# Reordering the split output-projection unit: product 5 moves ahead of product 4 for pair 2, with the shared partial sum parked in SBUF

A Trainium2 kernel in raw Bass, reviewed for correctness before it was run.

## The reference

~~~python
import numpy as np
import jax
import jax.numpy as jnp
def _softmax(x, axis=-1):
    return jax.nn.softmax(x, axis=axis)
def _gelu(x):
    return jax.nn.gelu(x, approximate=True)
def _silu(x):
    return jax.nn.silu(x)
def _sigmoid(x):
    return jax.nn.sigmoid(x)
def _layernorm(x, axis=-1, eps=1e-05):
    m = jnp.mean(x, axis=axis, keepdims=True)
    v = jnp.var(x, axis=axis, keepdims=True)
    return (x - m) / jnp.sqrt(v + eps)
def _scatter_add(tgt, idx, src, axis=0):
    return tgt.at[idx].add(src)
def _segment_sum(src, seg, n):
    return jax.ops.segment_sum(src, seg, n)
kernel_name = 'mk_adaln_attn_ffn_d1_seqx_r4_269f49'
def setup_inputs(seed: int=0):
    np.random.seed(seed)
    _w = jnp.asarray
    def _rec_inputs():
        import jax
        import jax.numpy as jnp
        _rk = jax.random.key(seed)
        x = -7.109e-05 + 0.9999 * jax.random.normal(jax.random.fold_in(_rk, 1), (32, 64, 1024), jnp.float32)
        _lenS = 64 - jax.random.randint(jax.random.fold_in(_rk, 7), (32,), 0, max(1, 64 // 4) + 1, jnp.int32)
        _lenS2 = 64 - jax.random.randint(jax.random.fold_in(_rk, 8), (32,), 0, max(1, 64 // 4) + 1, jnp.int32)
        itok_B_0_15 = jax.random.randint(jax.random.fold_in(_rk, 11), (32,), 0, 16, jnp.int32)
        itok_B_1_7 = jax.random.randint(jax.random.fold_in(_rk, 12), (32,), 1, 8, jnp.int32)
        return (x, itok_B_0_15, itok_B_1_7)
    x, itok_B_0_15, itok_B_1_7 = _rec_inputs()
    def _L0_cond_setup():
        import jax, jax.numpy as jnp
        import numpy as np
        NUM_CONDITIONS = 16
        IN_CH = 64
        OUT_CH = 64
        B = 64
        T = 1024
        key = jax.random.key(seed)
        k_x, k_w, k_c = jax.random.split(key, 3)
        x = jax.random.normal(k_x, (B, IN_CH, T), dtype=jnp.float32)
        bound = float(np.sqrt(6.0 / IN_CH))
        weights = jax.random.uniform(k_w, (NUM_CONDITIONS, IN_CH, OUT_CH), dtype=jnp.float32, minval=-bound, maxval=bound)
        condition = jax.random.randint(k_c, (B,), 0, NUM_CONDITIONS, dtype=jnp.int64)
        return {'x': x, 'weights': weights, 'condition': condition}
    _L0_cond_all = _L0_cond_setup()
    _L0_cond_in = {k: v for k, v in _L0_cond_all.items() if k in ('weights',)}
    del _L0_cond_all
    def _L0_attn_setup():
        import jax, jax.numpy as jnp
        import numpy as np
        import math
        B, S, DM = (1, 512, 1024)
        H, HKV, HD = (32, 8, 128)
        EPS = 1e-06
        NEG_INF = -1e+30
        def _alibi_slopes(n_heads: int) -> np.ndarray:
            start = 2 ** (-2 ** (-(math.log2(n_heads) - 3)))
            return np.array([start * start ** i for i in range(n_heads)], dtype=np.float32)
        def _rmsnorm(t, w):
            tf = t.astype(jnp.float32)
            inv = jax.lax.rsqrt(jnp.mean(tf * tf, axis=-1, keepdims=True) + EPS)
            return (tf * inv * w).astype(t.dtype)
        key = jax.random.key(seed)
        ks = jax.random.split(key, 5)
        std = 0.02
        return {'x': jax.random.normal(ks[0], (B, S, DM), dtype=jnp.float32), 'Wq': jax.random.normal(ks[1], (H * HD, DM), dtype=jnp.float32) * std, 'Wk': jax.random.normal(ks[2], (HKV * HD, DM), dtype=jnp.float32) * std, 'Wv': jax.random.normal(ks[3], (HKV * HD, DM), dtype=jnp.float32) * std, 'Wo': jax.random.normal(ks[4], (H * HD, DM), dtype=jnp.float32).T * (std / math.sqrt(2 * 32)), 'q_norm_w': jnp.ones((HD,), dtype=jnp.float32), 'k_norm_w': jnp.ones((HD,), dtype=jnp.float32)}
    _L0_attn_all = _L0_attn_setup()
    _L0_attn_in = {k: v for k, v in _L0_attn_all.items() if k in ('Wq', 'Wk', 'Wv', 'Wo', 'q_norm_w', 'k_norm_w')}
    del _L0_attn_all
    def _L0_cond2_setup():
        import jax, jax.numpy as jnp
        import numpy as np
        B, S, D_IN, D_OUT = (4, 512, 1024, 1024)
        N_ADAPTERS, MAX_RANK = (8, 16)
        key = jax.random.key(seed)
        ks = jax.random.split(key, 7)
        x = jax.random.normal(ks[0], (B, S, D_IN), dtype=jnp.float32)
        weight = jax.random.normal(ks[1], (D_OUT, D_IN), dtype=jnp.float32) * (1.0 / np.sqrt(D_IN))
        bias = jax.random.normal(ks[2], (D_OUT,), dtype=jnp.float32) * 0.01
        lora_a_weights = jax.random.normal(ks[3], (N_ADAPTERS, MAX_RANK, D_IN), dtype=jnp.float32) * (1.0 / np.sqrt(D_IN))
        lora_b_weights = jax.random.normal(ks[4], (N_ADAPTERS, D_OUT, MAX_RANK), dtype=jnp.float32) * 0.02
        scaling_factors = jax.random.uniform(ks[5], (N_ADAPTERS,), dtype=jnp.float32, minval=0.5, maxval=2.0)
        adapter_id = jax.random.randint(ks[6], (B,), 0, N_ADAPTERS, dtype=jnp.int64)
        return {'x': x, 'weight': weight, 'bias': bias, 'lora_a_weights': lora_a_weights, 'lora_b_weights': lora_b_weights, 'scaling_factors': scaling_factors, 'adapter_id': adapter_id}
    _L0_cond2_all = _L0_cond2_setup()
    _L0_cond2_in = {k: v for k, v in _L0_cond2_all.items() if k in ('weight', 'bias', 'lora_a_weights', 'lora_b_weights', 'scaling_factors')}
    del _L0_cond2_all
    def _L0_ffn_setup():
        import math
        import jax, jax.numpy as jnp
        import numpy as np
        SCALING = 16.0 / 32.0
        def real_fourier_orthogonal_multiply(c):
            n = c.shape[-1]
            sqrt_n = math.sqrt(n)
            pair_scale = math.sqrt(n / 2.0)
            max_f = (n - 1) // 2
            work = c.astype(jnp.float32)
            dc = (work[..., 0] * sqrt_n)[..., None].astype(jnp.complex64)
            cos = work[..., 1:1 + 2 * max_f:2] * pair_scale
            sin = work[..., 2:2 + 2 * max_f:2] * pair_scale
            mid = (cos - 1j * sin).astype(jnp.complex64)
            parts = [dc, mid]
            if n % 2 == 0:
                parts.append((work[..., -1] * sqrt_n)[..., None].astype(jnp.complex64))
            spectrum = jnp.concatenate(parts, axis=-1)
            return jnp.fft.irfft(spectrum, n=n, axis=-1).astype(c.dtype)
        key = jax.random.key(seed)
        ks = jax.random.split(key, 9)
        B, S, D_in, D_out, R0, R1, E = (4, 512, 1024, 1024, 32, 8, 3)
        x = jax.random.normal(ks[0], (B, S, D_in), dtype=jnp.float32)
        W_base = jax.random.normal(ks[1], (D_out, D_in), dtype=jnp.float32) * 0.02
        b_base = jax.random.normal(ks[2], (D_out,), dtype=jnp.float32) * 0.02
        enc0 = jax.random.normal(ks[3], (R0, D_in), dtype=jnp.float32) * 0.02
        enc1 = jax.random.normal(ks[4], (R1, D_in), dtype=jnp.float32) * 0.02
        coefs0 = jax.random.normal(ks[5], (E, D_out, R0), dtype=jnp.float32) * 0.02
        coefs1 = jax.random.normal(ks[6], (E, D_out, R1), dtype=jnp.float32) * 0.02
        mask0 = jax.random.randint(ks[7], (E, D_out, R0), 0, 2).astype(bool)
        mask1 = jax.random.randint(ks[8], (E, D_out, R1), 0, 2).astype(bool)
        return dict(x=x, W_base=W_base, b_base=b_base, enc0=enc0, enc1=enc1, coefs0=coefs0, coefs1=coefs1, mask0=mask0, mask1=mask1)
    _L0_ffn_all = _L0_ffn_setup()
    _L0_ffn_in = {k: v for k, v in _L0_ffn_all.items() if k in ('W_base', 'b_base', 'enc0', 'enc1', 'coefs0', 'coefs1', 'mask0', 'mask1')}
    del _L0_ffn_all
    return {'x': x, 'itok_B_0_15': itok_B_0_15, 'itok_B_1_7': itok_B_1_7, 'L0_cond_weights': _L0_cond_in['weights'], 'L0_attn_Wq': _L0_attn_in['Wq'], 'L0_attn_Wk': _L0_attn_in['Wk'], 'L0_attn_Wv': _L0_attn_in['Wv'], 'L0_attn_Wo': _L0_attn_in['Wo'], 'L0_attn_q_norm_w': _L0_attn_in['q_norm_w'], 'L0_attn_k_norm_w': _L0_attn_in['k_norm_w'], 'L0_cond2_weight': _L0_cond2_in['weight'], 'L0_cond2_bias': _L0_cond2_in['bias'], 'L0_cond2_lora_a_weights': _L0_cond2_in['lora_a_weights'], 'L0_cond2_lora_b_weights': _L0_cond2_in['lora_b_weights'], 'L0_cond2_scaling_factors': _L0_cond2_in['scaling_factors'], 'L0_ffn_W_base': _L0_ffn_in['W_base'], 'L0_ffn_b_base': _L0_ffn_in['b_base'], 'L0_ffn_enc0': _L0_ffn_in['enc0'], 'L0_ffn_enc1': _L0_ffn_in['enc1'], 'L0_ffn_coefs0': _L0_ffn_in['coefs0'], 'L0_ffn_coefs1': _L0_ffn_in['coefs1'], 'L0_ffn_mask0': _L0_ffn_in['mask0'], 'L0_ffn_mask1': _L0_ffn_in['mask1']}
def reference(x, itok_B_0_15, itok_B_1_7, L0_cond_weights, L0_attn_Wq, L0_attn_Wk, L0_attn_Wv, L0_attn_Wo, L0_attn_q_norm_w, L0_attn_k_norm_w, L0_cond2_weight, L0_cond2_bias, L0_cond2_lora_a_weights, L0_cond2_lora_b_weights, L0_cond2_scaling_factors, L0_ffn_W_base, L0_ffn_b_base, L0_ffn_enc0, L0_ffn_enc1, L0_ffn_coefs0, L0_ffn_coefs1, L0_ffn_mask0, L0_ffn_mask1):
    import jax
    import jax.numpy as jnp
    def _L0_cond_ref(x, weights, condition):
        import jax, jax.numpy as jnp
        import numpy as np
        NUM_CONDITIONS = 16
        IN_CH = 64
        OUT_CH = 64
        B = 64
        T = 1024
        W = weights[condition]
        return jnp.einsum('bct,bcd->bdt', x, W)
    def _L0_attn_ref(x, Wq, Wk, Wv, Wo, q_norm_w, k_norm_w):
        import jax, jax.numpy as jnp
        import numpy as np
        import math
        B, S, DM = (1, 512, 1024)
        H, HKV, HD = (32, 8, 128)
        EPS = 1e-06
        NEG_INF = -1e+30
        def _alibi_slopes(n_heads: int) -> np.ndarray:
            start = 2 ** (-2 ** (-(math.log2(n_heads) - 3)))
            return np.array([start * start ** i for i in range(n_heads)], dtype=np.float32)
        def _rmsnorm(t, w):
            tf = t.astype(jnp.float32)
            inv = jax.lax.rsqrt(jnp.mean(tf * tf, axis=-1, keepdims=True) + EPS)
            return (tf * inv * w).astype(t.dtype)
        b, s, _ = x.shape
        G = H // HKV
        q = (x @ Wq.T).reshape(b, s, H, HD).transpose(0, 2, 1, 3)
        k = (x @ Wk.T).reshape(b, s, HKV, HD).transpose(0, 2, 1, 3)
        v = (x @ Wv.T).reshape(b, s, HKV, HD).transpose(0, 2, 1, 3)
        q = _rmsnorm(q, q_norm_w)
        k = _rmsnorm(k, k_norm_w)
        qg = q.reshape(b, HKV, G, s, HD)
        scores = jnp.einsum('bkgqd,bksd->bkgqs', qg, k) / math.sqrt(HD)
        slopes = jnp.asarray(_alibi_slopes(H)).reshape(HKV, G)
        pos = jnp.arange(s, dtype=jnp.float32)
        rel = pos[None, :] - pos[:, None]
        bias = jnp.where(rel > 0, NEG_INF, slopes[:, :, None, None] * rel)
        attn = jax.nn.softmax(scores + bias[None], axis=-1)
        out = jnp.einsum('bkgqs,bksd->bkgqd', attn, v)
        out = out.reshape(b, H, s, HD).transpose(0, 2, 1, 3).reshape(b, s, H * HD)
        return out @ Wo.T
    def _L0_cond2_ref(x, weight, bias, lora_a_weights, lora_b_weights, scaling_factors, adapter_id):
        import jax, jax.numpy as jnp
        import numpy as np
        B, S, D_IN, D_OUT = (4, 512, 1024, 1024)
        N_ADAPTERS, MAX_RANK = (8, 16)
        base = jnp.einsum('bsi,oi->bso', x, weight) + bias
        a_sel = lora_a_weights[adapter_id]
        b_sel = lora_b_weights[adapter_id]
        scale = scaling_factors[adapter_id]
        low = jnp.einsum('bsi,bri->bsr', x, a_sel)
        delta = jnp.einsum('bsr,bor->bso', low, b_sel)
        return base + scale[:, None, None] * delta
    def _L0_ffn_ref(x, W_base, b_base, enc0, enc1, coefs0, coefs1, mask0, mask1):
        import math
        import jax, jax.numpy as jnp
        import numpy as np
        SCALING = 16.0 / 32.0
        def real_fourier_orthogonal_multiply(c):
            n = c.shape[-1]
            sqrt_n = math.sqrt(n)
            pair_scale = math.sqrt(n / 2.0)
            max_f = (n - 1) // 2
            work = c.astype(jnp.float32)
            dc = (work[..., 0] * sqrt_n)[..., None].astype(jnp.complex64)
            cos = work[..., 1:1 + 2 * max_f:2] * pair_scale
            sin = work[..., 2:2 + 2 * max_f:2] * pair_scale
            mid = (cos - 1j * sin).astype(jnp.complex64)
            parts = [dc, mid]
            if n % 2 == 0:
                parts.append((work[..., -1] * sqrt_n)[..., None].astype(jnp.complex64))
            spectrum = jnp.concatenate(parts, axis=-1)
            return jnp.fft.irfft(spectrum, n=n, axis=-1).astype(c.dtype)
        base = jnp.einsum('bsd,od->bso', x, W_base) + b_base
        e0 = jnp.einsum('bsd,rd->bsr', x, enc0)
        e1 = jnp.einsum('bsd,rd->bsr', x, enc1)
        w0 = coefs0 * mask0.astype(coefs0.dtype)
        w1 = coefs1 * mask1.astype(coefs1.dtype)
        decoded = jnp.einsum('bsr,eor->ebso', e0, w0) + jnp.einsum('bsr,eor->ebso', e1, w1)
        transformed = real_fourier_orthogonal_multiply(decoded)
        update = transformed.sum(axis=0)
        return base + update * SCALING
    x = x + _L0_attn_ref(_L0_cond_ref(x, L0_cond_weights, itok_B_0_15), L0_attn_Wq, L0_attn_Wk, L0_attn_Wv, L0_attn_Wo, L0_attn_q_norm_w, L0_attn_k_norm_w)
    x = x + _L0_ffn_ref(_L0_cond2_ref(x, L0_cond2_weight, L0_cond2_bias, L0_cond2_lora_a_weights, L0_cond2_lora_b_weights, L0_cond2_scaling_factors, itok_B_1_7), L0_ffn_W_base, L0_ffn_b_base, L0_ffn_enc0, L0_ffn_enc1, L0_ffn_coefs0, L0_ffn_coefs1, L0_ffn_mask0, L0_ffn_mask1)
    return x
_drawn_inputs = setup_inputs
def setup_inputs(seed=0):
    import zlib
    import numpy as np
    out = dict(_drawn_inputs(seed))
    spreads = {'L0_attn_q_norm_w': (1.0, 0.6), 'L0_attn_k_norm_w': (1.0, 0.6)}
    factors = {'L0_cond2_bias': 8.0,
     'L0_cond2_scaling_factors': 2.895,
     'L0_ffn_b_base': 3.555,
     'L0_ffn_enc1': 2.692,
     'L0_ffn_coefs1': 2.682}
    for name, (base, spread) in spreads.items():
        noise = np.random.default_rng([zlib.crc32(name.encode()), seed]).standard_normal(out[name].shape)
        drawn = base * np.exp(spread * noise) if base else spread * noise
        out[name] = jnp.asarray(drawn.astype(out[name].dtype))
    for name, factor in factors.items():
        out[name] = (out[name] * factor).astype(out[name].dtype)
    return out
~~~

## The kernel before

This version passed the check below.

Parts that the change does not touch are left out, as marked.

~~~python
from collections import Counter
from contextlib import ExitStack
import math
import numpy as np
import concourse.bass as bass
from concourse import mybir
F32 = mybir.dt.float32
F32R = mybir.dt.float32r
I32 = mybir.dt.int32
U8 = mybir.dt.uint8
ALU = mybir.AluOpType
ACT = mybir.ActivationFunctionType
AXIS = mybir.AxisListType
P = 128
BATCH, SEQ, DM = 32, 64, 1024
KT = DM // P
HEADS, KV_HEADS, HD = 32, 8, 128
GROUP = HEADS // KV_HEADS
TOKENS = BATCH * SEQ
BLOCK = 512
TILES = BLOCK // P
BLOCKS = TOKENS // BLOCK
BPT = P // SEQ
WIDE = 512
UNIT_CHUNKS = 4
CHUNK = 1024
RAWS = 4
SBUF_START, SBUF_END = 16512, 229368
SLOTS = 6
MAINS = 4
ADAPTERS, RANK = 8, 16
EXPERTS, ENC = 3, 40
W40 = KT * ENC
COEF = EXPERTS * W40
EPS = 1e-6
SCALING = 16.0 / 32.0
AT = dict(square=0.15, mean=1.3, scale=1.7,
          tq=2.8, tq_hi=3.4, tq_lo=3.9,
          s=4.8, s_add=5.5, s_exp=6.3, s_norm=6.4,
          tp=7.9, tp_hi=8, tp_lo=8.6,
          v=10, v_hi=10.7, v_lo=11.3,
          add=1.6,
          mix_split=7.4, mix=9.8, reload=5.1,
          x1=2.2, low=4.0, out=0.6,
          w_hi=0.3, w_lo=0.9)
OPS = (("11", "11", "a"), ("s3", "t3", "d"), ("12", "21", "a"), ("s2", "t2", "b"),
       ("s1", "t1", "e"), ("22", "t4", "b"), ("s4", "22", "e"))
QUADS = {"11": 0, "21": 1, "12": 2, "22": 3}
LEFT = {"11": 0, "s3": 1, "12": 2, "s2": 1, "s1": 0, "22": 3, "s4": 2}
A_SLOTS = 3
SUM_AT = {"t1": 1, "t2": 3, "t3": 0, "t4": 2}
LEFT_AT = (dict(s3=-9, s2=-3, s1=2.6, s4=6.6, op=(-8, -6, -2, 4.4, 8.4, 12.4, 16.4)),
           dict(s3=-9, s2=-1, s1=2.6, s4=6.6, op=(-7.6, -3.6, 0.4, 4.4, 8.4, 12.4, 16.4)))
QUARTERS = 4
PART_OF = [(n + 2) % TILES for n in range(KT + 1)]
def units():
    out = []
    for blk in range(BLOCKS):
        out += [("kv", blk, 0), ("q", blk, 0), ("q", blk, 1), ("kv", blk, 1), ("o", blk, 0),
                ("q", blk, 2), ("q", blk, 3), ("kv", blk, 2), ("o", blk, 1),
                ("q", blk, 4), ("q", blk, 5), ("kv", blk, 3), ("o", blk, 2),
                ("q", blk, 6), ("q", blk, 7), ("p", blk, 2), ("o", blk, 3),
                ("f", blk, 0), ("f", blk, 1)]
    return out
def ops_of(unit):
    kind, blk, pair = unit
    if kind == "p":
        return range(4, len(OPS))
    return range(4 if pair == 2 else len(OPS))
def tiles_of(blk):
    return (0, 1, 2, 3) if blk % 2 == 0 else (2, 3, 0, 1)
def is_o(unit):
    return unit[0] in ("o", "p")
def steps_of(unit):
    return len(ops_of(unit)) if is_o(unit) else TILES
def chunks_of(unit):
    return 2 * len(ops_of(unit)) if is_o(unit) else UNIT_CHUNKS
class Plan:
    def __init__(self):
        self.stages, self.count, self.number = [], Counter(), {}
        self.quarter, self.side = 0, {}
        self.emptied = {}
        self.bank = {"qt": None, "s": None, "pt": None, "pv": None}
        self.mains, self.main_of, self.main_before, self.main_left = 0, {}, {}, [None] * MAINS
        self.held = set()
        self.raw_of, self.raw_taken = {}, {}
        self.raws, self.raws_used = 0, RAWS + 2
        self.buffer = [None] * (RAWS + 2)
    def add(self, stage, *key):
        self.count[stage] += 1
        self.number[stage, key] = self.count[stage]
        self.stages.append((stage, key))
    def fill(self, bank, stage, key, emptied_by):
# ... lines 94 to 106 left out
    def load(self, what, taken_by):
# ... lines 108 to 112 left out
        self.add(f"raw{i}", what)
    def later(self, delay, work):
        self.at(self.quarter, delay, work)
    def at(self, base, delay, work):
        self.side.setdefault(base + delay, []).append(work)
    def tick(self):
        self.quarter += 1
        while self.side and min(self.side) <= self.quarter:
            for work in self.side.pop(min(self.side)):
                work()
class Order(Plan):
    def __init__(self):
# ... lines 125 to 133 left out
        self.heads_left, self.heads_before = ("fx_store", ()), {}
        self.kept_before = {}
        self.op_steps = [k for k, (u, i) in enumerate(self.steps) if is_o(self.units[u])]
        self.op = {}
# ... lines 138 to 299 left out
    def preparations(self):
        free, out, last = [], [], -math.inf
        for u, c in self.chunks:
# ... lines 303 to 305 left out
            else:
                free.append(first + QUARTERS * (TILES - 1) + c + 1)
        for n in range(len(self.chunks)):
            if n >= SLOTS:
                last = max(free[n - SLOTS] + AT["w_hi"], last + 1.8)
            out.append(last)
        return out
    def prepare(self, both=False):
# ... lines 314 to 316 left out
        kind, blk, number = self.units[u]
        if c == 0 and kind == "kv" and number == 0 and blk > 0:
            self.gather(blk)
        self.load(n, ("w_lo", (n,)))
# ... lines 321 to 323 left out
        else:
            self.later(AT["w_lo"] - AT["w_hi"], lambda: self.add("w_lo", n))
    def blocks(self):
        for n in range(SLOTS, len(self.chunks)):
            self.at(self.prepared_at[n], 0, self.prepare)
        for at, pair in ((0, 0), (28, 1)):
            self.right_factors(pair, at, 14)
        for pair in (2, 3):
            self.right_factors(pair, QUARTERS * (self.first_step["o", 0, pair - 2] + len(OPS)), 19)
        for u, unit in enumerate(self.units):
            if unit[0] == "o":
                self.left_factors(unit)
        for k, (u, i) in enumerate(self.steps):
# ... lines 337 to 345 left out
            elif is_o(self.units[u]):
                self.o_step(k, blk, n, ops_of(self.units[u])[i])
            else:
                self.f_step(k, blk, n, tiles_of(blk + 1)[i])
        while self.side:
            self.tick()
    def right_factors(self, pair, start, apart):
        def loads(c):
            for i in range(4):
                self.add(f"t_load{i}", pair, c)
        def stores(c):
            for i in range(4):
                self.add(f"t_store{i}", pair, c)
        for c in range(2):
            self.at(start + apart * c, 0.5, lambda c=c: loads(c))
            for i, stage in enumerate(("t1", "t2", "t3", "t4")):
                self.at(start + apart * c, 6 + 0.8 * i, lambda c=c, stage=stage: self.add(stage, pair, c))
            self.at(start + apart * c, 9.7, lambda c=c: stores(c))
    def left_factors(self, unit):
        kind, blk, pair = unit
        start, when = QUARTERS * self.first_step[unit], LEFT_AT[pair == KV_HEADS // 2 - 1]
        for name in ("s3", "s2", "s1", "s4"):
            self.at(start, when[name], lambda name=name: self.add(name, blk, pair))
        if pair == 0:
            self.kept_before[blk, pair] = "mix_mm", (blk, tiles_of(blk)[3], 1)
        else:
            self.kept_before[blk, pair] = "v1_in", (self.op[blk, pair - 1, 3], 1)
        def rest(m):
            self.add("op_lo", self.op[blk, pair, m])
            if m == len(OPS) - 1:
                self.heads_left = "op_lo", (self.op[blk, pair, m],)
        for m in range(len(OPS)):
            self.at(start, when["op"][m], lambda m=m: self.add("op_hi", self.op[blk, pair, m]))
            self.at(start, when["op"][m] + 0.8, lambda m=m: rest(m))
    def wide(self, k, emptied_by):
        self.main("mm", (k, 0), emptied_by)
        for c in range(QUARTERS):
            self.add("mm", k, c)
            if c < QUARTERS - 1:
                self.tick()
    def kv_step(self, k):
        self.wide(k, ("scale", (k,)))
        self.tick()
        base = self.quarter
        self.add("v_hi", k)
        def after_scale():
            self.add("gain", k)
            self.at(base, AT["tq"], transpose)
        def transpose():
            self.fill("qt", "key_t", (k,), "k_lo")
            self.at(base, AT["tq_hi"], lambda: self.add("k_hi", k))
            self.at(base, AT["tq_lo"], lambda: self.add("k_lo", k))
        self.norm(k, lambda: self.add("v_lo", k), after_scale)
    def norm(self, k, after_mean, after_scale):
        self.norm_no[k] = len(self.norms)
        self.norms.append(k)
        def mean():
            self.add("mean", k)
            self.add("rstd", k)
            after_mean()
        def scale():
            self.add("scale", k)
            after_scale()
        self.later(AT["square"], lambda: self.add("square", k))
        self.later(AT["mean"], mean)
        self.later(AT["scale"], scale)
    def q_step(self, k, g, t):
        self.wide(k, ("scale", (k,)))
# ... lines 414 to 416 left out
        def transpose():
            self.fill("qt", "query_t", (k,), "q_lo")
            self.at(base, AT["tq_hi"], q_hi)
            self.at(base, AT["tq_lo"], lambda: self.add("q_lo", k))
        def q_hi():
            self.queries_before[k] = self.queries_left
# ... lines 423 to 427 left out
            for stage in ("alibied", "biased", "peak", "shifted"):
                self.add(stage, k)
        def normalise():
            for stage in ("total", "inverse", "prob"):
                self.add(stage, k)
        def transpose_p():
            self.fill("pt", "prob_t", (k,), "p_lo")
            self.at(base, AT["tp_hi"], lambda: self.add("p_hi", k))
            self.at(base, AT["tp_lo"], lambda: self.add("p_lo", k))
        def values():
            self.fill("pv", "pv", (k,), "heads")
            self.at(base, AT["v_hi"], heads)
        def heads():
            self.heads_before[k] = self.heads_left
            self.add("heads", k)
        def after_scale():
            for when, work in (("tq", transpose), ("s", scores), ("s_add", softmax), ("s_exp", lambda: self.add("exp", k)),
                               ("s_norm", normalise), ("tp", transpose_p), ("v", values)):
                self.at(base, AT[when], work)
        self.norm(k, lambda: None, after_scale)
    def o_step(self, k, blk, pair, m):
        op = [self.op[blk, pair, n] for n in range(len(OPS))]
        lo, hi = tiles_of(blk)[0:2], tiles_of(blk)[2:4]
        last_pair = pair == KV_HEADS // 2 - 1
        if m == 4 and op[3] < k - 1:
            self.add("u2", k, 0)
            self.later(1.9, lambda: self.add("u2", k, 1))
        for tp in range(2):
            if m == 0:
                self.main("mm", (k, 2 * tp), ("c11", (op[2], tp)))
            elif m == 1:
                self.held.add(self.main("mm", (k, 2 * tp), ("v7_out", (k, tp))))
            elif m == 4:
                self.main("mm", (k, 2 * tp), ("c12", (op[6], tp)))
            for c in range(2):
                self.add("mm", k, 2 * tp + c)
                self.tick()
            if m == 0:
                self.later(AT["out"], lambda tp=tp: self.add("v1_out", k, tp))
            elif m == 1:
                self.later(AT["out"], lambda tp=tp: self.v7(op, tp))
            elif m == 2:
                self.later(AT["out"], lambda tp=tp: self.add("c11", k, tp))
            elif m == 3 and op[4] == k + 1:
                self.later(AT["out"], lambda tp=tp: self.add("u2", op[4], tp))
            elif m == 4:
                self.later(AT["out"], lambda tp=tp: self.add("c22", k, tp))
            elif m == 5:
                self.held.discard(self.main_of["mm", (op[1], 2 * tp)])
                self.later(AT["out"], lambda tp=tp: self.add("c21", k, tp))
                if last_pair:
                    self.later(AT["out"] + AT["x1"], lambda tp=tp: self.transpose_x1(blk, hi[tp]))
            elif m == 6:
                self.later(AT["out"], lambda tp=tp: self.add("c12", k, tp))
                if last_pair:
                    self.later(AT["out"] + AT["x1"], lambda tp=tp: self.transpose_x1(blk, lo[tp]))
        if last_pair and m == 3:
            self.later(2, lambda: self.add("fx_load0", blk))
        if last_pair and m == 4:
            self.later(2, lambda: self.add("fx_load1", blk))
        if last_pair and m >= 5:
            self.later(AT["low"], lambda: self.low_rank(blk, (hi if m == 5 else lo)[0] // 2))
        if last_pair and m == len(OPS) - 1:
            self.x_left = [("mm", (k, 3)), ("v7_add", (op[1], 1))]
    def v7(self, op, tp):
        self.add("v7_out", op[1], tp)
        self.later(1.5, lambda: self.add("v7_add", op[1], tp))
        self.main("v1_in", (op[3], tp), ("c21", (op[5], tp)), self.main_of["mm", (op[1], 2 * tp)])
        self.add("v1_in", op[3], tp)
    def transpose_x1(self, blk, t):
        for i, bank in enumerate(("qt", "s")):
            self.fill(bank, "x1_t", (blk, t, i), "a_lo")
            self.bank[bank] = "a_lo", ("x1", blk, t, i)
            self.act("x1", blk, t, i)
        self.add("biased_x", blk, t)
    def low_rank(self, blk, pair):
        self.fill("pt", "low_mm", (blk, pair), "low_masked")
        self.add("low_masked", blk, pair)
        self.queries_before["low", blk, pair] = self.queries_left
        self.add("low_hi", blk, pair)
        self.add("low_lo", blk, pair)
    def f_step(self, k, blk, u, t):
# ... lines 510 to 513 left out
        def finish():
            self.add("acc", k, u)
            if u == 1:
                self.add(f"out{t}", blk)
        self.later(AT["add"], finish)
        if u == 1 and blk + 1 < BLOCKS:
            self.later(AT["reload"], lambda: self.add(f"x{t}", blk + 1))
            self.later(AT["mix_split"], lambda: self.split_mix(blk + 1, t))
            self.later(AT["mix"], lambda: self.mix(blk + 1, t))
DMA_STAGES = ("coefs", "masks", "mixidx", "const", "mixw_load", "first", "raw", "x", "out", "f_store",
              "t_load", "t_store", "fx_load", "fx_store")
# ... lines 525 to 534 left out
def build_program(nc, d, out):
    order = Order()
    ctx = ExitStack()
    with ctx:
# ... lines 539 to 551 left out
        quads_at = end[0]
        quads = sb("quads", [P, len(QUADS), 2, GROUP, P])
        extra = at(quads_at, "extra", [P, 4, CHUNK], F32R)
        mask8 = at(quads_at + 8 * CHUNK, "mask8", [P, COEF], U8)
        kept_at = end[0]
        kept = sb("kept", [P, 2, 2, WIDE])
        x_odd = at(kept_at, "x_odd", [P, 2, CHUNK], F32R)
        act_hi = sb("act_hi", [P, KT, BLOCK], F32R)
# ... lines 560 to 596 left out
        main_bank = [ctx.enter_context(nc.psum_tensor(f"main{i}", [P, WIDE], F32)) for i in range(MAINS)]
        qt_bank = ctx.enter_context(nc.psum_tensor("qt_bank", [P, WIDE], F32))
        s_bank = ctx.enter_context(nc.psum_tensor("s_bank", [P, WIDE], F32))
        pt_bank = ctx.enter_context(nc.psum_tensor("pt_bank", [P, WIDE], F32))
        pv_bank = ctx.enter_context(nc.psum_tensor("pv_bank", [P, BPT, 256], F32))
        f_scratch = nc.dram_tensor("f_scratch", [2, UNIT_CHUNKS, P, 2, WIDE], F32).ap()
        extra_scratch = nc.dram_tensor("extra_scratch", [P, 4, CHUNK], F32).ap()
        t_scratch = nc.dram_tensor("t_scratch", [KV_HEADS // 2, 4, 2, P, CHUNK], F32).ap()
        done = {stage: ctx.enter_context(nc.semaphore(f"s_{stage}")) for stage in order.count}
# ... lines 606 to 673 left out
        def tile_of(k):
            return step(k)[3]
        def bank_of(stage, *key):
            return main_bank[order.main_of[stage, key]]
        def o_step(blk, pair, m):
            return order.op[blk, pair, m]
        def norm_bank(k):
# ... lines 681 to 759 left out
        def _(eng):
# ... lines 761 to 767 left out
            def main(stage, *key):
                before = order.main_before[stage, key]
                if before is not None:
                    w.wait_ge(before[0], *before[1])
                return bank_of(stage, *key)
            def empty(stage, *key):
                if order.emptied[stage, key] is not None:
# ... lines 775 to 782 left out
            for stage, key in order.stages:
# ... lines 784 to 836 left out
                elif stage == "x1_t":
# ... lines 838 to 840 left out
                    tp = tiles_of(blk).index(t) % 2
                    w.wait_ge("c21", o_step(blk, last, 5), tp)
                    w.wait_ge("v7_add", o_step(blk, last, 1), tp)
                    if t in tiles_of(blk)[0:2]:
                        w.wait_ge("c12", o_step(blk, last, 6), tp)
                    for j in range(4):
                        mm = eng.transpose(act_banks[i][:, tile(j)], acc[:, t, tile(4 * i + j)], ident[:, :])
                    mm.then_inc(done["x1_t"], 1)
                elif stage == "low_mm":
                    blk, pair = key
                    empty("low_mm", blk, pair)
                    w.wait_ge("fx_load0", blk)
                    act_here("x1", blk, 2 * pair + 1)
                    cols = slice(2 * pair * P, (2 * pair + 2) * P)
                    terms = [(loraa_hi[:, kt, :], loraa_lo[:, kt, :], act_hi[:, kt, cols], act_lo[:, kt, cols]) for kt in range(KT)]
                    products(pt_bank[:, 0:2 * P], terms, True, True).then_inc(done["low_mm"], 1)
                elif stage == "mm" and step(key[0])[0] == "o":
                    k, c = key
                    kind, blk, pair, m = step(k)
                    tp, c = divmod(c, 2)
                    use = OPS[m][2]
                    if c == 0:
                        if m in (0, 1):
                            bank = main("mm", k, 2 * tp)
                        elif m == 2:
                            w.wait_ge("v1_out", o_step(blk, pair, 0), tp)
                            bank = bank_of("mm", o_step(blk, pair, 0), 2 * tp)
                        elif m == 3:
                            w.wait_ge("v1_in", k, tp)
                            bank = bank_of("v1_in", k, tp)
                        elif m == 4:
                            w.wait_ge("u2", k, tp)
                            bank = bank_of("mm", k, 2 * tp)
                        elif m == 5:
                            bank = bank_of("v1_in", o_step(blk, pair, 3), tp)
                        else:
                            w.wait_ge("c22", o_step(blk, pair, 4), tp)
                            bank = bank_of("mm", o_step(blk, pair, 4), 2 * tp)
                    w.wait_ge("op_hi", k)
                    w.wait_ge("op_lo", k)
                    n = chunk_of(k, c)
                    weights_here(n)
                    terms = [(lefts[:, left_slot(k), 0, tp, 2 * c + j, :], lefts[:, left_slot(k), 1, tp, 2 * c + j, :],
                              *half_chunk(ring, n % SLOTS, j)) for j in range(2)]
                    products(bank[:, :], terms, c == 0 and m in (0, 1), c == 1, further=True).then_inc(done["mm"], 1)
                elif stage == "mm":
                    k, c = key
                    kind, blk, n, t = step(k)
                    chunk = chunk_of(k, c)
                    if c == 0:
                        bank = main("mm", k, 0)
                    act_here("x1" if kind == "f" else "mix", blk, t)
                    weights_here(chunk)
                    terms = [(act_hi[:, kt, tile(t)], act_lo[:, kt, tile(t)], *half_chunk(ring, chunk % SLOTS, kt % 2))
                             for kt in (2 * c, 2 * c + 1)]
                    if kind == "f" and c == QUARTERS - 1:
                        w.wait_ge("low_hi", *f_low(blk, t))
                        w.wait_ge("low_lo", *f_low(blk, t))
                        w.wait_ge("fx_load1", blk)
# ... lines 900 to 946 left out
        def _(eng):
            w = Waits(eng, order, done)
            def copy(dst, src, stage):
                eng.activation(dst, src, ACT.Copy).then_inc(done[stage], 1)
            def raw_here(what):
# ... lines 952 to 954 left out
            for stage, key in order.stages:
# ... lines 956 to 965 left out
                elif stage == "coef_hi":
                    w.wait_ge("coef_scaled")
                    copy(coef_hi, coef_raw[:, 0:W40], "coef_hi")
                elif stage == "enc_hi":
                    copy(enc_hi, raw_here(("enc",))[0:ENC, :], "enc_hi")
                elif stage == "ones":
                    w.wait_ge("ones_set")
                    copy(ones, ones_f, "ones")
                elif stage == "pt_zero":
                    w.wait_ge("ones_set")
# ... lines 976 to 1040 left out
                elif stage == "w_hi":
# ... lines 1042 to 1047 left out
                    else:
# ... lines 1049 to 1052 left out
                        else:
                            w.wait_ge("mm", order.first_step[unit] + TILES - 1, c)
                    copy(ring_part(n, 0), src, "w_hi")
                elif stage == "v_hi":
                    k, = key
# ... lines 1058 to 1060 left out
                    else:
                        w.wait_ge("weff_mm", KT, 1, 3)
                    copy(v_hi[:, tile_of(k), :, :], norm_bank(k)[:, 2 * HD:4 * HD].rearrange("p (j n) -> p j n", j=2), "v_hi")
                elif stage == "square":
                    k, = key
# ... lines 1066 to 1071 left out
                elif stage == "k_hi":
# ... lines 1073 to 1076 left out
                    else:
                        w.wait_ge("weff_mm", KT, 1, 3)
                    copy(keys_out(k)[0], qt_bank[:, 0:2 * P].rearrange("p (j b n) -> p j b n", j=2, b=BPT), "k_hi")
                elif stage == "q_hi":
                    k, = key
# ... lines 1082 to 1084 left out
                    else:
                        w.wait_ge("bias_mm", 1)
                    copy(qt_hi[:, :, :, :].rearrange("p b h n -> p h b n"),
                         qt_bank[:, :].rearrange("p (h b n) -> p h b n", h=GROUP, b=BPT), "q_hi")
                elif stage == "exp":
# ... lines 1090 to 1106 left out
                elif stage == "heads":
# ... lines 1108 to 1112 left out
                    w.wait_ge(used, *of)
                    copy(quads[:, 2 * (g % 2) + i // 2, i % 2, :, :].rearrange("p h (b n) -> p b h n", b=BPT),
                         pv_bank[:, :, :].rearrange("p b (h n) -> p b h n", h=GROUP), "heads")
                elif stage == "op_hi":
                    k, = key
                    kind, blk, pair, m = step(k)
                    factor = OPS[m][0]
                    if factor[0] == "s":
                        w.wait_ge(factor, blk, pair)
                    else:
                        group, half = divmod(QUADS[factor], 2)
                        for i in (2 * half, 2 * half + 1):
                            w.wait_ge("heads", order.first_step["q", blk, 2 * pair + group] + i)
                    before = order.op_steps.index(k) - A_SLOTS
                    if before >= 0:
                        w.wait_ge("mm", order.op_steps[before], 3)
                    if blk == 0:
                        for i in range(4):
                            w.wait_ge(f"t_store{i}", min(pair + 1, 3), 1)
                    w.wait_ge("mix_mm", blk, tiles_of(blk)[2], 1)
                    copy(lefts[:, left_slot(k), 0, :, :, :], quads[:, LEFT[factor], :, :, :], "op_hi")
                elif stage == "v1_out":
                    k, tp = key
                    w.wait_ge("mm", k, 2 * tp + 1)
                    kind, blk, pair, m = step(k)
                    used, of = order.kept_before[blk, pair]
                    w.wait_ge(used, *of)
                    copy(kept[:, 0, tp, :], bank_of("mm", k, 2 * tp)[:, :], "v1_out")
                elif stage == "v7_out":
                    k, tp = key
                    w.wait_ge("mm", k, 2 * tp + 1)
                    if order.number["v7_add", key] > 2:
                        w.wait_ge("v7_add", *order.stages_of["v7_add"][order.number["v7_add", key] - 3])
                    copy(kept[:, 1, tp, :], bank_of("mm", k, 2 * tp)[:, :], "v7_out")
                elif stage == "v1_in":
                    k, tp = key
                    kind, blk, pair, m = step(k)
                    w.wait_ge("v7_out", o_step(blk, pair, 1), tp)
                    w.wait_ge("v1_out", o_step(blk, pair, 0), tp)
                    copy(bank_of("v1_in", k, tp)[:, :], kept[:, 0, tp, :], "v1_in")
                elif stage == "u2":
                    k, tp = key
                    kind, blk, pair, m = step(k)
                    before = o_step(blk, pair, 3)
                    w.wait_ge("mm", before, 2 * tp + 1)
                    emptied, of = order.main_before["mm", (k, 2 * tp)]
                    w.wait_ge(emptied, *of)
                    copy(bank_of("mm", k, 2 * tp)[:, :], bank_of("v1_in", before, tp)[:, :], "u2")
                elif stage.startswith("t_load"):
                    pair, c = key
                    i = int(stage[-1])
                    if c == 1:
                        w.wait_ge(f"t_store{i}", pair, 0)
                    elif pair == 1:
                        w.wait_ge(f"t_store{i}", 0, 1)
                    elif pair > 1:
                        w.wait_ge("mm", o_step(0, pair - 2, len(OPS) - 1), 3)
                    else:
                        w.wait_ge("weff_mm", KT, 1, 3)
                    eng.dma_start(sums[i][:, :], d["wo"][pair, i, c]).then_inc(done[stage], 16)
                elif stage.startswith("t_store"):
                    pair, c = key
                    i = int(stage[-1])
                    name = next(t for t in SUM_AT if SUM_AT[t] == i)
                    w.wait_ge(name, pair, c)
                    eng.dma_start(t_scratch[pair, int(name[1]) - 1, c], sums[i][:, :]).then_inc(done[stage], 16)
                elif stage == "fx_store":
                    w.wait_ge("loraa_lo")
                    w.wait_ge("beff_lo", 1)
                    eng.dma_start(extra_scratch, f32(extra[:, :, :])).then_inc(done[stage], 16)
                elif stage == "low_hi":
                    blk, pair = key
                    w.wait_ge("low_masked", blk, pair)
                    left, of = order.queries_before["low", blk, pair]
                    w.wait_ge(left, *of)
                    copy(low_h[:, slice(2 * pair * P, (2 * pair + 2) * P)], prob[:, :], "low_hi")
        @block.vector
        def _(eng):
            w = Waits(eng, order, done)
            def low(dst, src, upper, stage, *key, of=None):
                w.wait_ge(of if of else stage[:-2] + "hi", *key)
                eng.tensor_tensor(dst, src, f32(upper), ALU.subtract).then_inc(done[stage], 1)
            def add(dst, a, b, stage):
                eng.tensor_tensor(dst, a, b, ALU.add).then_inc(done[stage], 1)
            for stage, key in order.stages:
# ... lines 1198 to 1211 left out
                elif stage == "coef_lo":
                    low(coef_lo, coef_raw[:, 0:W40], coef_hi, stage)
                elif stage == "enc_lo":
                    low(enc_lo, raw[order.raw_of["enc",]][0:ENC, :], enc_hi, stage)
                elif stage == "basis_lo":
                    c, = key
                    low(setup_part(1, c, 1), raw[order.raw_of["basis", c]], setup_part(1, c, 0), stage, c)
                elif stage == "stat_lo":
                    n, = key
                    cols = tile(PART_OF[n])
                    low(act_lo[:, :, cols], stationary_raw(n).rearrange("p (k n) -> p k n", k=KT), act_hi[:, :, cols], stage, n)
                elif stage == "wt":
                    u, = key
# ... lines 1225 to 1228 left out
                elif stage == "wt_lo":
                    u, = key
                    low(wt_lo[:, half_of(u)], qn[u][0:ENC, :], wt_hi[:, half_of(u)], stage, u)
                elif stage == "fold":
                    u, c, j = key
                    i = order.raw_of["base", u, c]
                    w.wait_ge(f"raw{i}", ("base", u, c))
                    w.wait_ge("enc_mm", u, c, j)
                    add(raw[i][:, half_of(j)], bank_of("enc_mm", *key)[:, :], raw[i][:, half_of(j)], stage)
                elif stage == "weff_lo":
                    u, c = key
                    slot = weff_slot[u]
                    low(setup_part(slot, c, 1), raw[order.raw_of["base", u, c]], setup_part(slot, c, 0), stage, u, c)
                elif stage == "beff_lo":
                    u, = key
                    bank = bank_of("weff_mm", KT, u)
                    low(beff_lo[:, half_of(u)], bank[:, :], beff_hi[:, half_of(u)], stage, u)
                elif stage == "bsum":
                    u, i = key
# ... lines 1248 to 1258 left out
                elif stage == "bias_lo":
                    u, = key
                    low(bias_parts[:, u, 1, :], qn[u][:, :], bias_parts[:, u, 0, :], stage, u)
                elif stage == "bias_add":
                    u, = key
                    w.wait_ge("bias_mm", u)
                    w.wait_ge("const", 8)
                    add(bias_eff[:, half_of(u)], bank_of("bias_mm", u)[:, :], bias_eff[:, half_of(u)], stage)
                elif stage == "loraa_lo":
                    low(loraa_lo[:, :, :], raw[order.raw_of["lora_a",]].rearrange("p (k n) -> p k n", k=KT), loraa_hi[:, :, :], stage)
# ... lines 1269 to 1377 left out
                elif stage == "p_lo":
                    k, = key
                    w.wait_ge("p_hi", k)
                    for b in range(BPT):
                        rest = eng.tensor_tensor(pt_lo[rows_of(b), b, :], pt_bank[rows_of(b), 0:256], f32(pt_hi[rows_of(b), b, :]),
                                                 ALU.subtract)
                    rest.then_inc(done[stage], 1)
                elif stage == "s3":
                    blk, pair = key
# ... lines 1387 to 1389 left out
                elif stage == "s2":
                    blk, pair = key
                    w.wait_ge("op_hi", o_step(blk, pair, 1))
                    w.wait_ge("op_lo", o_step(blk, pair, 1))
                    for i in (2, 3):
                        w.wait_ge("heads", order.first_step["q", blk, 2 * pair + 1] + i)
                    eng.tensor_tensor(quad("21"), quad("22"), quad("21"), ALU.subtract).then_inc(done[stage], 1)
                elif stage == "s1":
                    blk, pair = key
                    w.wait_ge("s2", blk, pair)
                    w.wait_ge("op_hi", o_step(blk, pair, 0))
                    w.wait_ge("op_lo", o_step(blk, pair, 0))
                    eng.tensor_tensor(quad("11"), quad("11"), quad("21"), ALU.add).then_inc(done[stage], 1)
                elif stage == "s4":
                    blk, pair = key
                    w.wait_ge("s2", blk, pair)
                    w.wait_ge("op_hi", o_step(blk, pair, 2))
                    w.wait_ge("op_lo", o_step(blk, pair, 2))
                    eng.tensor_tensor(quad("12"), quad("12"), quad("21"), ALU.subtract).then_inc(done[stage], 1)
                elif stage == "v7_add":
# ... lines 1410 to 1413 left out
                    if pair > 0:
                        w.wait_ge("c21", o_step(blk, pair - 1, 5), tp)
                    else:
                        w.wait_ge(f"x{t}", blk)
# ... lines 1418 to 1442 left out
                elif stage in ("c11", "c22", "c21", "c12"):
# ... lines 1444 to 1449 left out
                    if stage[1] == "2":
                        w.wait_ge("v7_add", o_step(blk, pair, 1), tp)
                    if stage == "c21":
                        bank = bank_of("v1_in", o_step(blk, pair, 3), tp)
# ... lines 1454 to 1462 left out
                elif stage == "low_masked":
                    blk, pair = key
                    w.wait_ge("low_mm", blk, pair)
                    before = [k for k, in order.stages_of["prob_t"] if k < order.first_step["f", blk, 0]]
                    w.wait_ge("prob_t", before[-1])
                    if order.number[stage, key] > 1:
                        w.wait_ge("low_lo", *order.stages_of["low_lo"][order.number[stage, key] - 2])
# ... lines 1470 to 1481 left out
        def _(eng):
            w = Waits(eng, order, done)
            for stage, key in order.stages:
# ... lines 1485 to 1514 left out
                elif stage in ("fx_load0", "fx_load1"):
# ... lines 1516 to 1519 left out
                    w.wait_ge("s4", blk, last)
                    w.wait_ge("op_lo", o_step(blk, last, 4 if i == 0 else 6))
                    eng.dma_start(extra[:, i:i + 2, :], extra_scratch[:, i:i + 2, :]).then_inc(done[stage], 16)
                elif stage == "biased_x":
# ... lines 1524 to 1562 left out
def kernel(x, itok_B_0_15, itok_B_1_7, L0_cond_weights, L0_attn_Wq, L0_attn_Wk, L0_attn_Wv, L0_attn_Wo,
# ... lines 1564 to 1568 left out
    A = np.asarray
# ... lines 1570 to 1605 left out
    for name, a in host.items():
        a = np.ascontiguousarray(a)
        arrays[f"in_{name}"] = a
        aps[name] = nc.dram_tensor(f"in_{name}", a.shape, mybir.dt.from_np(a.dtype), kind="ExternalInput").ap()
    out = nc.dram_tensor("out_tokens", (TOKENS // P, P, DM), F32, kind="ExternalOutput").ap()
# ... lines 1611 to 1614 left out
~~~

## The change

The output projection for each head pair is a seven-product fast matrix multiplication, and pair 2 is split into an "o" unit and a later "p" unit so that the last query units run in between. The change moves product 5 into the first part, so the first part runs 0, 1, 2, 3, 5 and the second only 4 and 6. That releases the two held PSUM banks before the query steps. The sum U2, which products 4 and 5 both extend, is copied to `kept` by a new `u2_out` stage before product 5 accumulates on it, and `u2` later restores it into a fresh bank. Left-factor copies are issued in execution order.

~~~diff
--- before.py
+++ after.py
@@ -40,9 +40,9 @@
           tp=7.9, tp_hi=8, tp_lo=8.6,
           v=10, v_hi=10.7, v_lo=11.3,
           add=1.6,
           mix_split=7.4, mix=9.8, reload=5.1,
-          x1=2.2, low=4.0, out=0.6,
+          x1=2.2, low=4.0, out=0.6, c22=0.2,
           w_hi=0.3, w_lo=0.9)
 OPS = (("11", "11", "a"), ("s3", "t3", "d"), ("12", "21", "a"), ("s2", "t2", "b"),
        ("s1", "t1", "e"), ("22", "t4", "b"), ("s4", "22", "e"))
 QUADS = {"11": 0, "21": 1, "12": 2, "22": 3}
@@ -64,10 +64,10 @@
     return out
 def ops_of(unit):
     kind, blk, pair = unit
     if kind == "p":
-        return range(4, len(OPS))
-    return range(4 if pair == 2 else len(OPS))
+        return 4, 6
+    return (0, 1, 2, 3, 5) if pair == 2 else range(len(OPS))
 def tiles_of(blk):
     return (0, 1, 2, 3) if blk % 2 == 0 else (2, 3, 0, 1)
 def is_o(unit):
     return unit[0] in ("o", "p")
@@ -367,17 +367,20 @@
         for name in ("s3", "s2", "s1", "s4"):
             self.at(start, when[name], lambda name=name: self.add(name, blk, pair))
         if pair == 0:
             self.kept_before[blk, pair] = "mix_mm", (blk, tiles_of(blk)[3], 1)
+        elif pair == 3:
+            self.kept_before[blk, pair] = "u2", (self.op[blk, 2, 4], 1)
         else:
             self.kept_before[blk, pair] = "v1_in", (self.op[blk, pair - 1, 3], 1)
         def rest(m):
             self.add("op_lo", self.op[blk, pair, m])
             if m == len(OPS) - 1:
                 self.heads_left = "op_lo", (self.op[blk, pair, m],)
-        for m in range(len(OPS)):
-            self.at(start, when["op"][m], lambda m=m: self.add("op_hi", self.op[blk, pair, m]))
-            self.at(start, when["op"][m] + 0.8, lambda m=m: rest(m))
+        order = sorted(range(len(OPS)), key=lambda m: self.op[blk, pair, m])
+        for at, m in zip(when["op"], order):
+            self.at(start, at, lambda m=m: self.add("op_hi", self.op[blk, pair, m]))
+            self.at(start, at + 0.8, lambda m=m: rest(m))
     def wide(self, k, emptied_by):
         self.main("mm", (k, 0), emptied_by)
         for c in range(QUARTERS):
             self.add("mm", k, c)
@@ -448,18 +451,18 @@
     def o_step(self, k, blk, pair, m):
         op = [self.op[blk, pair, n] for n in range(len(OPS))]
         lo, hi = tiles_of(blk)[0:2], tiles_of(blk)[2:4]
         last_pair = pair == KV_HEADS // 2 - 1
-        if m == 4 and op[3] < k - 1:
-            self.add("u2", k, 0)
-            self.later(1.9, lambda: self.add("u2", k, 1))
+        apart = op[4] > op[5]
         for tp in range(2):
             if m == 0:
                 self.main("mm", (k, 2 * tp), ("c11", (op[2], tp)))
             elif m == 1:
                 self.held.add(self.main("mm", (k, 2 * tp), ("v7_out", (k, tp))))
             elif m == 4:
                 self.main("mm", (k, 2 * tp), ("c12", (op[6], tp)))
+                if apart:
+                    self.add("u2", k, tp)
             for c in range(2):
                 self.add("mm", k, 2 * tp + c)
                 self.tick()
             if m == 0:
@@ -467,12 +470,12 @@
             elif m == 1:
                 self.later(AT["out"], lambda tp=tp: self.v7(op, tp))
             elif m == 2:
                 self.later(AT["out"], lambda tp=tp: self.add("c11", k, tp))
-            elif m == 3 and op[4] == k + 1:
-                self.later(AT["out"], lambda tp=tp: self.add("u2", op[4], tp))
+            elif m == 3:
+                self.later(AT["out"], lambda tp=tp: self.add("u2_out", k, tp) if apart else self.add("u2", op[4], tp))
             elif m == 4:
-                self.later(AT["out"], lambda tp=tp: self.add("c22", k, tp))
+                self.later(AT["c22"] if apart else AT["out"], lambda tp=tp: self.add("c22", k, tp))
             elif m == 5:
                 self.held.discard(self.main_of["mm", (op[1], 2 * tp)])
                 self.later(AT["out"], lambda tp=tp: self.add("c21", k, tp))
                 if last_pair:
@@ -871,8 +874,10 @@
                         elif m == 4:
                             w.wait_ge("u2", k, tp)
                             bank = bank_of("mm", k, 2 * tp)
                         elif m == 5:
+                            if o_step(blk, pair, 4) > k:
+                                w.wait_ge("u2_out", o_step(blk, pair, 3), tp)
                             bank = bank_of("v1_in", o_step(blk, pair, 3), tp)
                         else:
                             w.wait_ge("c22", o_step(blk, pair, 4), tp)
                             bank = bank_of("mm", o_step(blk, pair, 4), 2 * tp)
@@ -1149,16 +1154,25 @@
                     kind, blk, pair, m = step(k)
                     w.wait_ge("v7_out", o_step(blk, pair, 1), tp)
                     w.wait_ge("v1_out", o_step(blk, pair, 0), tp)
                     copy(bank_of("v1_in", k, tp)[:, :], kept[:, 0, tp, :], "v1_in")
+                elif stage == "u2_out":
+                    k, tp = key
+                    w.wait_ge("mm", k, 2 * tp + 1)
+                    w.wait_ge("v1_in", k, tp)
+                    copy(kept[:, 0, tp, :], bank_of("v1_in", k, tp)[:, :], "u2_out")
                 elif stage == "u2":
                     k, tp = key
                     kind, blk, pair, m = step(k)
                     before = o_step(blk, pair, 3)
-                    w.wait_ge("mm", before, 2 * tp + 1)
                     emptied, of = order.main_before["mm", (k, 2 * tp)]
                     w.wait_ge(emptied, *of)
-                    copy(bank_of("mm", k, 2 * tp)[:, :], bank_of("v1_in", before, tp)[:, :], "u2")
+                    if o_step(blk, pair, 5) < k:
+                        w.wait_ge("u2_out", before, tp)
+                        copy(bank_of("mm", k, 2 * tp)[:, :], kept[:, 0, tp, :], "u2")
+                    else:
+                        w.wait_ge("mm", before, 2 * tp + 1)
+                        copy(bank_of("mm", k, 2 * tp)[:, :], bank_of("v1_in", before, tp)[:, :], "u2")
                 elif stage.startswith("t_load"):
                     pair, c = key
                     i = int(stage[-1])
                     if c == 1:
~~~

## The check

The check is the build for the chip, then a run in the instruction-level simulator with its race detector on. The run must end, and the outputs must be finite and agree with the reference within bounds. The ways it can end:

A. it passes
B. a data race: two accesses to the same memory (SBUF, PSUM or DRAM) that nothing orders, a PSUM bank conflict among them
C. a semaphore race: a wait that different increments can meet, or an increment or clear that is not ordered with a wait and can change what the wait sees
D. deadlock or hang: instructions wait on each other for ever, whether the build finds the cycle, the simulator stops, or the run times out
E. NaN or inf turns up in an output or on the way
F. wrong values: finite, but they differ from the reference by more than the check allows
G. a read of memory that was never written or still holds another tile's data, or an access out of bounds
H. the build refuses the kernel: no space, an operand or instruction that the hardware rules do not allow, or a check of the builder such as low-precision accumulation
I. the chip stops the program with an error

## The review, before the run

Every engine walks `order.stages` in list order. A wait on something later in the list is therefore safe only if that event does not depend on a later stage of the waiting engine.

**Parked sum (`kept[:, 0]`).** `u2_out` waits for `mm(k, 2*tp+1)` and `v1_in(k, tp)`, so the bank is complete and the earlier read of `kept` is over. `u2` waits for `u2_out`. Pair 3's `v1_out` waits for `"u2", (self.op[blk, 2, 4], 1)`. Safe.

**Bank of `v1_in`.** Product 5 writes it only after `w.wait_ge("u2_out", o_step(blk, pair, 3), tp)`. With product 3 starting at quarter Q, `u2_out` is listed at Q+3 and Q+5. The matmuls that need it are at Q+4 and Q+6. Safe.

**Bank of product 4.** Assuming plain rotation, the eight query steps use all four banks. `u2` then takes banks emptied by the `scale` of q7 steps 0 and 1, already listed. The query matmuls are `WIDE`, so the written-bits should be set over the whole bank and accumulation onto the restored sum works, as the Trainium skill's PSUM page describes.

**`acc`.** `c21` of pair 2 now precedes `c22`, while pair 3's `v7_add` names only `c21`. `c22` is still ordered: product 6 waits for `c22`, pair 3's product 1 follows on TensorE, `v7_out` waits for that product, and `v7_add` must wait for `v7_out`. Safe.

**Left slots.** Copies are sorted by step, matching `op_steps.index(k) - A_SLOTS`. For pair 2 they land at ticks 5, 9, 13 and 17, after the releasing matmuls at 3, 7, 11 and 15. `op_lo` of product 6 remains last, so `heads_left` holds. Chunk counts become 10 and 4, still 14 in all.

**Left factors of pair 3: the place that deserves the least trust.** They are timed backwards from the start of `("o", blk, 3)`, and the unit before it has shrunk. Let R be the quarter at which q7 ends and "p" begins.

- Before: "p" had three products, 12 quarters, so pair 3 started at R+12. `LEFT_AT[1]` puts `s2` at -1, which is R+11. `heads` of q7's last step comes at base + `v_hi` = R+10.7 and was listed just ahead of it.
- After: `return 4, 6` leaves 8 quarters, so pair 3 starts at R+8 and `s2` is listed at R+7. `LEFT_AT` is unchanged.

`s2` for pair 3 waits, through `for i in (2, 3)`, on `heads` of `order.first_step["q", blk, 2 * pair + 1] + i`, that is q7 steps 2 and 3. Step 2 has base R-4, so its `heads` is at R+6.7, just in time. Step 3 has base R: `prob_t` R+7.9, `p_hi` R+8, `p_lo` R+8.6, `pv` R+10, `heads` R+10.7.

This is a cycle, not merely a stall. `s2` and `p_lo` are both in the vector block, and `s2` now precedes `p_lo` of q7 step 3. The Trainium skill's PSUM page calls the VectorE queue strict FIFO, so `p_lo` cannot pass a blocked `s2`. `s2` waits for `heads` (ScalarE), `heads` needs `pv` (TensorE), `pv` reads the `pt_lo` that `p_lo` writes, and `p_lo` sits behind `s2`.

The base used in `q_step` is partly hidden, but it follows `wide`, so it is at least R-1. Even then `p_lo` is at R+7.6, still after `s2`. Other pairs have a 16-quarter "kv" unit before them and `s2` at -3, hence R+13. Block 0 already reaches the cycle.

Other pair-3 factors fit: `s3` at R-1 needs q6 heads by R-5.3, and product 2's copy at R+8.4 needs q7 step 1 heads at R+2.7.

**Numerics and build.** The parked copy is fp32, like `v1_out`. One extra semaphore should fit.

Chances: A 7%, B 3%, C 1%, D 85%, E 1%, F 2%, G 0.5%, H 0.5%, I 0%.

Forecast: D.

## The result

The version deadlocked.

~~~text
DeadlockException: Deadlock detected!
simulate(): machine quiescent with 18 timeline(s) still parked — deadlock:
  core 0 I-17503: parked on SemWait { wait: SyncWait { sync_type: semaphore, id: 210, ant_name: Some("s_pv"), wait_mode: sem_ge_imm, wait_value: Some(32), wait_reg: None }, receive_overhead_ns: 8 }
  core 0 I-17505: parked on DeviceAcquire { device: Engine { engine: Activation, component: WAIT_STAGE }, role: OTHER, parts: DeviceParts { mask: 65535, mode: 0 } }
  core 0 I-22590: parked on SemWait { wait: SyncWait { sync_type: semaphore, id: 211, ant_name: Some("s_heads"), wait_mode: sem_ge_imm, wait_value: Some(32), wait_reg: None }, receive_overhead_ns: 7 }
  core 0 I-22592: parked on DeviceAcquire { device: Engine { engine: DVE, component: WAIT_STAGE }, role: OTHER, parts: DeviceParts { mask: 65535, mode: 0 } }
  core 0 I-22594: parked on DeviceAcquire { device: Engine { engine: DVE, component: WAIT_STAGE }, role: OTHER, parts: DeviceParts { mask: 65535, mode: 0 } }
  core 0 I-22595: parked on DeviceAcquire { device: Engine { engine: DVE, component: WAIT_STAGE }, role: OTHER, parts: DeviceParts { mask: 65535, mode: 0 } }
  core 0 I-22597: parked on DeviceAcquire { device: Engine { engine: DVE, component: WAIT_STAGE }, role: OTHER, parts: DeviceParts { mask: 65535, mode: 0 } }
  core 0 I-22599: parked on DeviceAcquire { device: Engine { engine: DVE, component: WAIT_STAGE }, role: OTHER, parts: DeviceParts { mask: 65535, mode: 0 } }
  core 0 I-22601: parked on DeviceAcquire { device: Engine { engine: DVE, component: WAIT_STAGE }, role: OTHER, parts: DeviceParts { mask: 65535, mode: 0 } }
  core 0 I-22603: parked on DeviceAcquire { device: Engine { engine: DVE, component: WAIT_STAGE }, role: OTHER, parts: DeviceParts { mask: 65535, mode: 0 } }
  core 0 I-22605: parked on DeviceAcquire { device: Engine { engine: DVE, component: WAIT_STAGE }, role: OTHER, parts: DeviceParts { mask: 65535, mode: 0 } }
  core 0 I-22613: parked on DeviceAcquire { device: Engine { engine: DVE, component: ISSUE_QUEUE }, role: OTHER, parts: DeviceParts { mask: 65535, mode: 0 } }
  core 0 I-27253: parked on SemWait { wait: SyncWait { sync_type: semaphore, id: 218, ant_name: Some("s_s4"), wait_mode: sem_ge_imm, wait_value: Some(4), wait_reg: None }, receive_overhead_ns: 8 }
  core 0 I-480: parked on SemWait { wait: SyncWait { sync_type: semaphore, id: 167, ant_name: Some("s_w_lo"), wait_mode: sem_ge_imm, wait_value: Some(94), wait_reg: None }, receive_overhead_ns: 0 }
  core 0 I-5104: parked on SemW
~~~

## The repair

A later version passed the same check. Against the failing version:

~~~diff
--- before.py
+++ after.py
@@ -44,19 +44,19 @@
           x1=2.2, low=4.0, out=0.6, c22=0.2,
           w_hi=0.3, w_lo=0.9)
 OPS = (("11", "11", "a"), ("s3", "t3", "d"), ("12", "21", "a"), ("s2", "t2", "b"),
        ("s1", "t1", "e"), ("22", "t4", "b"), ("s4", "22", "e"))
 QUADS = {"11": 0, "21": 1, "12": 2, "22": 3}
 LEFT = {"11": 0, "s3": 1, "12": 2, "s2": 1, "s1": 0, "22": 3, "s4": 2}
 A_SLOTS = 3
 SUM_AT = {"t1": 1, "t2": 3, "t3": 0, "t4": 2}
 LEFT_AT = (dict(s3=-9, s2=-3, s1=2.6, s4=6.6, op=(-8, -6, -2, 4.4, 8.4, 12.4, 16.4)),
-           dict(s3=-9, s2=-1, s1=2.6, s4=6.6, op=(-7.6, -3.6, 0.4, 4.4, 8.4, 12.4, 16.4)))
+           dict(s3=-9, s2=3.4, s1=4.6, s4=7.6, op=(-7.6, -3.6, -0.4, 4.4, 8.4, 12.4, 16.4)))
 QUARTERS = 4
 PART_OF = [(n + 2) % TILES for n in range(KT + 1)]
 def units():
     out = []
     for blk in range(BLOCKS):
         out += [("kv", blk, 0), ("q", blk, 0), ("q", blk, 1), ("kv", blk, 1), ("o", blk, 0),
                 ("q", blk, 2), ("q", blk, 3), ("kv", blk, 2), ("o", blk, 1),
                 ("q", blk, 4), ("q", blk, 5), ("kv", blk, 3), ("o", blk, 2),
                 ("q", blk, 6), ("q", blk, 7), ("p", blk, 2), ("o", blk, 3),
~~~

## Why

The kernel emits each engine's instructions by walking one list, `order.stages`. An engine that stops at a wait therefore cannot run anything later in its part of the list.

**What moved.** `LEFT_AT[1]` times pair 3's left factors from the start of the `("o", blk, 3)` unit, with `s2=-1`. Let R be the quarter in which q7 ends and the "p" unit begins. Each product step takes four quarters.

- Before: `range(4, len(OPS))` gave "p" three products. Pair 3 began at R+12 and `s2` was listed at R+11.
- After: `return 4, 6` gives two. Pair 3 begins at R+8 and `s2` is listed at R+7.

`s2` waits for `heads` of `order.first_step["q", blk, 2 * pair + 1] + i` for `i in (2, 3)`. For pair 3 that is the third and fourth steps of q7. The fourth step, with base R, is listed thus: `prob_t` R+7.9, `p_hi` R+8, `p_lo` R+8.6, `pv` R+10, `heads` R+10.7. The line that sets `base` in `q_step` is left out. If it were R-1, `p_lo` would stand at R+7.6, still after `s2`.

**The cycle, in code order.**
- VectorE: `s2` of pair 3 stands first, then `p_lo` of q7's last step.
- TensorE: `pv` of that step needs the `pt_lo` that `p_lo` writes.
- ScalarE: `heads` of that step follows `p_hi` and waits for `pv`.

So `s2` waits for `heads`, `heads` for `pv`, `pv` for `p_lo`, and `p_lo` is stuck behind `s2`. In the older order `s2` stood at R+11, after all of them.

**The tool text fits.** A block has eight "q" units of four steps, so the 32nd `heads` and the 32nd `pv` both belong to the last step of q7 in block 0.
- I-22590 is parked on `s_heads` at 32, with DVE instructions queued behind it. That fits the second `heads` wait of `s2`.
- I-17503 is parked on `s_pv` at 32, next to an Activation entry. That is `heads`.
- I-27253 is parked on `s_s4` at 4, which fits an `fx_load` stage waiting for block 0's fourth `s4`. `s4` itself waits for `s2`, so this is a consequence.
- The text breaks off at I-5104, so no wait in it can be named as TensorE's. The `s_w_lo` wait at 94 is not placed here.

**The repair** changes only `LEFT_AT[1]`.
- `s2=3.4` lists `s2` at R+11.4, after `heads` at R+10.7. This cures the cycle. No wait is removed, so nothing is silenced.
- `s1=4.6` must go with it. `s1` waits for `s2` on the same engine. Left at 2.6 it would be listed at R+10.6, before `s2`, and VectorE would block on itself (not run).
- `s4` from 6.6 to 7.6 is not needed for the order, since 6.6 already follows 3.4. Product 2's `op_hi` from 0.4 to -0.4 is not part of the cycle either; it lists that copy at R+7.6. No run separates these two from the first two.

By this arithmetic a smaller repair would put `s2` above 2.7 (for base R), so that it is listed after `heads`, but before product 3's copy at 4.4, with `s1` after it and before product 4's copy at 8.4 (not run).

The `u2_out` copy, the `kept` waits, the reordered `op_hi` copies and `c22=0.2` stay in the version that passes, so none of them is a fault by itself.

## On a chip

The same hang would be expected on a chip: the waits are in the instruction streams, and the skill's PSUM page says the ScalarE and VectorE queues are strict FIFO, so `p_lo` could not pass the blocked `s2`. The skill's page on hangs lists unsatisfiable semaphore waits as a cause of hanging kernels. No chip run is shown.

## The review in hindsight

The review named the letter and the cause. The deciding step was to notice that the left factors of pair 3 "are timed backwards from the start of `("o", blk, 3)`, and the unit before it has shrunk", and then to compute `s2` before and after: R+11 against R+7.

The second sound step was to tell a late wait from a cycle. It placed `s2` and `p_lo` in the same vector block and found `p_lo` behind `s2`. It also covered the hidden `base` by checking R-1 as well as R. Its claim that block 0 already reaches the cycle is borne out by the waits at 32.

No real flaw shows. It did not go on to say that `s1` at 2.6 would have to move together with `s2`, which matters for a repair but not for the forecast.

## What to carry to other kernels

When a schedule places work at a negative offset from the start of a unit, changing the length of the unit before it moves that work relative to the work timed from earlier units. Recompute the listed position of each such stage against the stages it waits for. If a wait comes to stand on an in-order engine ahead of an instruction that its own event depends on, the result is a deadlock and not a stall. When a stage is moved later, check the same-engine stages that wait for it and move those that would now stand before it.
